# Second-layer sparse attention loop: pipeline deepened by one tile across the tensor, scalar and vector engines, with buffer rings resized

A Trainium2 kernel in raw Bass, reviewed for correctness before it was run.

## The reference

~~~python
import numpy as np
import jax
import jax.numpy as jnp
def _softmax(x, axis=-1):
    return jax.nn.softmax(x, axis=axis)
def _gelu(x):
    return jax.nn.gelu(x, approximate=True)
def _silu(x):
    return jax.nn.silu(x)
def _sigmoid(x):
    return jax.nn.sigmoid(x)
def _layernorm(x, axis=-1, eps=1e-05):
    m = jnp.mean(x, axis=axis, keepdims=True)
    v = jnp.var(x, axis=axis, keepdims=True)
    return (x - m) / jnp.sqrt(v + eps)
def _scatter_add(tgt, idx, src, axis=0):
    return tgt.at[idx].add(src)
def _segment_sum(src, seg, n):
    return jax.ops.segment_sum(src, seg, n)
kernel_name = 'mk_adj_preln_d2_adj_r2_7977ea'
def setup_inputs(seed: int=0):
    np.random.seed(seed)
    _w = jnp.asarray
    def _rec_inputs():
        import jax
        import jax.numpy as jnp
        _gk = jax.random.key(seed)
        x = -0.0005207 + 1.001 * jax.random.normal(jax.random.fold_in(_gk, 1), (8192, 128), jnp.float32)
        _a = jax.random.bernoulli(jax.random.fold_in(_gk, 2), 0.000976562, (8192, 8192))
        adj = _a.astype(jnp.int32)
        return (x, adj)
    x, adj = _rec_inputs()
    def _L0_gnn_setup():
        import jax, jax.numpy as jnp
        import numpy as np
        N, D, H = (4096, 128, 128)
        KEEP_RATIO = 0.5
        TEMP = 1.0
        COS_EPS = 0.0001
        NEG = -9000000000000000.0
        def _cos_normalize(x):
            n = jnp.linalg.norm(x, axis=-1, keepdims=True)
            return x / jnp.maximum(n, COS_EPS)
        key = jax.random.key(seed)
        k1, k2, k3, k4 = jax.random.split(key, 4)
        features = jax.random.normal(k1, (N, D), dtype=jnp.float32)
        adj = jax.random.randint(k2, (N, N), 0, 2, dtype=jnp.int32)
        Wq = jax.random.normal(k3, (H, D), dtype=jnp.float32) * 0.001
        Wk = jax.random.normal(k4, (H, D), dtype=jnp.float32) * 0.001
        return {'features': features, 'adj': adj, 'Wq': Wq, 'Wk': Wk}
    _L0_gnn_all = _L0_gnn_setup()
    _L0_gnn_in = {k: v for k, v in _L0_gnn_all.items() if k in ('Wq', 'Wk')}
    del _L0_gnn_all
    def _L1_gnn_setup():
        import jax, jax.numpy as jnp
        import numpy as np
        N = 4096
        D_IN = 128
        D_OUT = 128
        NEG_INF = -9000000000000000.0
        key = jax.random.key(seed)
        k1, k2, k3, k4 = jax.random.split(key, 4)
        node_features = jax.random.normal(k1, (N, D_IN), dtype=jnp.float32)
        adjacency_matrix = jax.random.randint(k2, (N, N), 0, 2, dtype=jnp.int32)
        W = jax.random.normal(k3, (D_OUT, D_IN), dtype=jnp.float32) / np.sqrt(D_IN)
        b_W = jnp.zeros((D_OUT,), dtype=jnp.float32)
        a_vec = jax.random.normal(k4, (2 * D_OUT,), dtype=jnp.float32) / np.sqrt(2 * D_OUT)
        b_a = jnp.zeros((1,), dtype=jnp.float32)
        return {'node_features': node_features, 'adjacency_matrix': adjacency_matrix, 'W': W, 'b_W': b_W, 'a_vec': a_vec, 'b_a': b_a}
    _L1_gnn_all = _L1_gnn_setup()
    _L1_gnn_in = {k: v for k, v in _L1_gnn_all.items() if k in ('W', 'b_W', 'a_vec', 'b_a')}
    del _L1_gnn_all
    return {'x': x, 'adj': adj, 'L0_gnn_Wq': _L0_gnn_in['Wq'], 'L0_gnn_Wk': _L0_gnn_in['Wk'], 'L1_gnn_W': _L1_gnn_in['W'], 'L1_gnn_b_W': _L1_gnn_in['b_W'], 'L1_gnn_a_vec': _L1_gnn_in['a_vec'], 'L1_gnn_b_a': _L1_gnn_in['b_a']}
def reference(x, adj, L0_gnn_Wq, L0_gnn_Wk, L1_gnn_W, L1_gnn_b_W, L1_gnn_a_vec, L1_gnn_b_a):
    import jax
    import jax.numpy as jnp
    def _L0_gnn_ref(features, adj, Wq, Wk):
        import jax, jax.numpy as jnp
        import numpy as np
        N, D, H = (4096, 128, 128)
        KEEP_RATIO = 0.5
        TEMP = 1.0
        COS_EPS = 0.0001
        NEG = -9000000000000000.0
        def _cos_normalize(x):
            n = jnp.linalg.norm(x, axis=-1, keepdims=True)
            return x / jnp.maximum(n, COS_EPS)
        Qn = _cos_normalize(features @ Wq.T)
        Kn = _cos_normalize(features @ Wk.T)
        raw_att = Kn @ Qn.T
        att = jnp.where(adj > 0, raw_att, NEG) * TEMP
        att = jax.nn.softmax(att, axis=1)
        prop_fea = att @ features
        adj_mask = (jnp.sum(adj, axis=1) > 0).astype(features.dtype)[:, None]
        prop_fea = adj_mask * prop_fea + (1.0 - adj_mask) * features
        return (1.0 - KEEP_RATIO) * prop_fea + KEEP_RATIO * features
    def _L1_gnn_ref(node_features, adjacency_matrix, W, b_W, a_vec, b_a):
        import jax, jax.numpy as jnp
        import numpy as np
        N = 4096
        D_IN = 128
        D_OUT = 128
        NEG_INF = -9000000000000000.0
        h = node_features @ W.T + b_W
        a1, a2 = (a_vec[:D_OUT], a_vec[D_OUT:])
        e = (h @ a1)[:, None] + (h @ a2)[None, :] + b_a[0]
        e = jnp.where(e > 0, e, 0.2 * e)
        scores = jnp.where(adjacency_matrix > 0, e, jnp.float32(NEG_INF))
        attention = jax.nn.softmax(scores, axis=1)
        h_prime = attention @ h
        return h_prime
    h = jnp.maximum(_layernorm(x, axis=-1), 0.0)
    x = x + _L0_gnn_ref(h, adj, L0_gnn_Wq, L0_gnn_Wk)
    h = jnp.maximum(_layernorm(x, axis=-1), 0.0)
    x = x + _L1_gnn_ref(h, adj, L1_gnn_W, L1_gnn_b_W, L1_gnn_a_vec, L1_gnn_b_a)
    return x
_drawn_inputs = setup_inputs
def setup_inputs(seed=0):
    import zlib
    import numpy as np
    out = dict(_drawn_inputs(seed))
    spreads = {'L1_gnn_b_W': (0.0, 0.1)}
    factors = {}
    for name, (base, spread) in spreads.items():
        noise = np.random.default_rng([zlib.crc32(name.encode()), seed]).standard_normal(out[name].shape)
        drawn = base * np.exp(spread * noise) if base else spread * noise
        out[name] = jnp.asarray(drawn.astype(out[name].dtype))
    for name, factor in factors.items():
        out[name] = (out[name] * factor).astype(out[name].dtype)
    return out
~~~

## The kernel before

This version passed the check below.

Parts that the change does not touch are left out, as marked.

~~~python
import concourse.bass as bass
from concourse import mybir
from contextlib import ExitStack
class Chain:
    def __init__(self, eng, sem):
        self.eng, self.sem, self.at, self.n = eng, sem, 0, 0
    def __call__(self, instruction):
        self.n += 1
        instruction.then_inc(self.sem, 1)
        self.eng.wait_ge(self.sem, self.at + self.n)
    def add(self, instruction):
        self.n += 1
        instruction.then_inc(self.sem, 1)
        return self.n
    def wait(self, n):
        self.eng.wait_ge(self.sem, self.at + n)
    def loop(self, i, first, per):
        self.start, self.first, self.per = self.at + self.n, first, per
        self.at, self.n = self.start + (i - first) * per, 0
    def ended(self, end):
        assert self.n == self.per, (self.n, self.per)
        self.at, self.n = self.start + (end - self.first) * self.per, 0
def peel(eng, link, first, end, body):
    before = link.n if link else 0
    body(first, True)
    per = link.n - before if link else 0
    with eng.Fori(first + 1, end) as i:
        if link:
# ... lines 29 to 32 left out
def adjacency_layers(nc, x, adj, wq, wk, w, b_w, a_vec, b_a, out):
    fp32, fp16, bf16, i32, fp8 = mybir.dt.float32, mybir.dt.float16, mybir.dt.bfloat16, mybir.dt.int32, mybir.dt.float8e4
    ALU, ACT, AX = mybir.AluOpType, mybir.ActivationFunctionType, mybir.AxisListType
    N, D = x.shape
    P = 128
    T = N // P
    PAIRS = T // 2
    TB = 4
    NB = T // TB
    BITS, POS = 16, 8
    WORDS = N // BITS
    HALF = WORDS // 2
    TOP = 16
    ROUNDS = 3
    ONE8 = 9
    EXP0 = 127 + POS
    assert HALF == 1 << POS and BITS + POS <= 24
    S, K = 24, 5
    QT, C = 8, 27
    NQ = T // QT
    SPAN = ((0, 4), (2, 8), (5, 11), (8, 14), (12, 18), (15, 21), (18, 24), (21, 27))
    GIVEN = (range(0, 4), range(4, 8), range(8, 11), range(11, 14), range(14, 18), range(18, 21), range(21, 24), range(24, 27))
    SETS = ((range(0, 2), range(2, 4)), (range(4, 6), range(6, 8)), (range(8, 11),), (range(11, 14),),
            (range(14, 16), range(16, 18)), (range(18, 21),), (range(21, 24),), (range(24, 27),))
    MOST, WIDE = 4, 6 * P
    SLOTS = K + MOST
    PAIRED = [(end - first) for first, end in SPAN]
    AT1, MASKS1 = 8, 10
    GR1, CR1 = 7, 28
    RN, ONE = D, D + 1
    ROW = D + 2
    CODE, ID, OFF, REC = D, D + S, D + S + 1, D + S + 2
    EPS, COS_EPS, LEAK, KEEP = 1e-5, 1e-4, 0.2, 0.5
    FAR = 1e38
    OUT = float(1 << 113)
    DENSE_FAR = 3e38
    RING, PIECE_BITS = 6, 4
    PIECE, PIECES = PIECE_BITS * WORDS, BITS // PIECE_BITS
    GR, CR, HR, DR = 5, 20, 8, 3
    LEAD = 3
    AHEAD = 2 * LEAD
    tab0 = nc.dram_tensor("tab0", (N + 1, ROW), fp32).ap()
    tab1 = nc.dram_tensor("tab1", (N + 1, ROW), fp32).ap()
    kp_tab = nc.dram_tensor("kp_tab", (N, D), fp32).ap()
    adj_t = adj.rearrange("(t p) c -> t p c", p=P)
    out_t = out.rearrange("(t p) c -> t p c", p=P)
    x_t = x.rearrange("(t p) c -> p t c", p=P)
    adj_b = adj.rearrange("(b p s) c -> b s p c", p=P, s=TB)
    out_b = out.rearrange("(b p s) c -> b s p c", p=P, s=TB)
    x_b = x.rearrange("(b p s) c -> p b s c", p=P, s=TB)
    def rows_of(tab, t, n):
        return tab[1 + t * P:1 + (t + n) * P, :].rearrange("(s p) c -> p s c", p=P)
    def block_rows_of(tab, t, n):
# ... lines 86 to 88 left out
    with ctx:
        def sb(name, shape, dt=fp32):
            return ctx.enter_context(nc.sbuf_tensor(name, shape, dt))
        def sem(name):
            return ctx.enter_context(nc.semaphore(name))
        ident, below, iota = sb("ident", [P, P]), sb("below", [P, P]), sb("iota", [P, WIDE], fp16)
        slot_at, shift = sb("slot_at", [P, S]), sb("shift", [P, QT])
        ones16 = sb("ones16", [1, P], bf16)
# ... lines 97 to 117 left out
        A_W = RING * PIECE + T * REC + (GR * K + CR) * ROW + CR * REC
        arena = sb("arena", [P, A_W])
        pos = [0]
        def take(n):
            pos[0] += n
            assert pos[0] <= A_W
            return arena[:, pos[0] - n:pos[0]]
        ring = [take(PIECE) for _ in range(RING)]
        owner = take(T * REC).rearrange("p (t c) -> p t c", t=T)
        g_at = pos[0]
        G = [take(K * ROW).rearrange("p (s c) -> p s c", s=K) for _ in range(GR)]
        Gc = take(CR * ROW).rearrange("p (s c) -> p s c", s=CR)
        Ec = take(CR * REC).rearrange("p (s c) -> p s c", s=CR)
        ring_i = [r.bitcast(i32) for r in ring]
        ring8 = [r.bitcast(fp8).rearrange("p (n b) -> p n b", b=4)[:, :, 0] for r in ring]
        pos[0] = g_at
        hst = [take(TB * ROW).rearrange("p (s c) -> p s c", s=TB) for _ in range(HR)]
        hT = [take(TB * D).rearrange("p (s c) -> p s c", s=TB) for _ in range(2)]
        assert pos[0] <= g_at + (GR * K + CR) * ROW
        prod = [sb(f"prod{p}", [P, SLOTS, D]) for p in range(2)]
        qksq = [prod[p][:, 0:2 * TB, :] for p in range(2)]
        wraw = prod[0][:, 0:3, :].rearrange("p s c -> p (s c)")
        diag = [sb(f"diag{p}", [P, K, D]) for p in range(DR)]
        brow = prod[0][0:1, 3:5, :].rearrange("p s c -> p (s c)")[:, 0:D + 1]
        Wc = sb("Wc", [P, 9, P])
        W = [[Wc[:, c, :] for c in range(6)],
             [*(Wc[:, c, :] for c in range(6, 9)), *(proj[:, c * D:(c + 1) * D] for c in range(3))]]
        meanb = Wc[:, 0, :]
        R = [sb(f"R{p}", [P, WIDE]) for p in range(2)]
# ... lines 147 to 159 left out
        FLAT = 4 * TOP
# ... lines 161 to 170 left out
        ps = [ctx.enter_context(nc.psum_tensor(f"ps{i}", [P, 512], fp32))[:, :] for i in range(8)]
# ... lines 172 to 208 left out
        def constants_gpsimd(pool):
            link = Chain(pool, s_cpool)
            link(nc.gpsimd.memset(ident[:, :], 0.0))
            nc.gpsimd.affine_select(out=ident[:, :], in_=ident[:, :], compare_op=ALU.not_equal,
                                    fill=1.0, base=0, pattern=[[-1, P]], channel_multiplier=1).then_inc(s_const, 1)
            nc.gpsimd.memset(column[:, :], 1.0).then_inc(s_const, 1)
# ... lines 215 to 218 left out
            nc.gpsimd.affine_select(out=below[:, :], in_=below[:, :], compare_op=ALU.is_ge,
                                    fill=1.0, base=0, pattern=[[-1, P]], channel_multiplier=1).then_inc(s_const, 1)
            nc.gpsimd.iota(iota[:, :], [[1, WIDE]], base=0, channel_multiplier=0,
                           allow_small_or_imprecise_dtypes=True).then_inc(s_const, 1)
            nc.gpsimd.iota(slot_at[:, :], [[1, S]], base=0, channel_multiplier=0,
# ... lines 224 to 232 left out
        CONSTANTS = 11
        def weights_tensor(pe):
            pe.wait_ge(s_const, 2)
            pe.wait_ge(s_w, 128)
            nc.tensor.transpose(ps[3][:, 0:D], wraw[:, 0:D], ident[:, :])
            nc.tensor.transpose(ps[3][:, D:2 * D], wraw[:, D:2 * D], ident[:, :])
            nc.tensor.matmul(ps[3][:, 2 * D:3 * D], wraw[:, D:2 * D], wraw[:, 0:D], start=True, stop=True).then_inc(s_wt, 1)
            nc.tensor.transpose(ps[7][:, 0:D], wraw[:, 2 * D:3 * D], ident[:, :])
            nc.tensor.matmul(ps[7][:, D:D + 2], wraw[:, 2 * D:3 * D], avec[:, :], start=True, stop=True)
            nc.tensor.matmul(ps[7][:, 2 * D:3 * D], column[0:1, 0:1].to_broadcast([1, P]), brow[0:1, 0:D], start=True, stop=True)
# ... lines 243 to 246 left out
        def constants_vector(dve, link):
# ... lines 248 to 260 left out
            for b in range(BITS):
                nc.vector.tensor_scalar(fold[:, b, :], ident[:, :], float(1 << (POS + b + ONE8)), None,
                                        ALU.mult).then_inc(s_cdve, 1)
        MADE = 2 + HR + 2 + QT + BITS
# ... lines 265 to 275 left out
        COPIED = 5
        class Second:
# ... lines 278 to 291 left out
            def scalar_root(self, act, i):
# ... lines 293 to 296 left out
                act.wait_ge(self.root, 2 * i + 1)
                nc.scalar.activation(root0[:, :], lnv[:, :], ACT.Exp, scale=-0.5).then_inc(self.root, 1)
            def vector_stats(self, dve, link, i):
                dve.wait_ge(self.root, 2 * i + 2)
# ... lines 301 to 308 left out
            def scalar_h(self, act, i):
# ... lines 310 to 312 left out
                for p in range(2):
                    t = 2 * i + p
                    last = nc.scalar.activation(h2[:, p, :], res[:, t, :], ACT.Relu, bias=nb_all[:, t:t + 1],
                                                scale=rstd_all[:, t:t + 1])
                    last.then_inc(self.h, 1)
            def tensor_tr(self, pe, i):
# ... lines 319 to 321 left out
                for p in range(2):
                    last = nc.tensor.transpose(second_ps[:, p * D:(p + 1) * D], h2[:, p, :], ident[:, :])
                last.then_inc(self.tr, 1)
            def scalar_hT(self, act, i):
                act.wait_ge(self.tr, i + 1)
                if i >= 1:
                    act.wait_ge(self.pr, i)
                nc.scalar.activation(hT2[:, :], second_ps[:, 0:2 * D], ACT.Copy,
                                     accum_out=hsum[:, i:i + 1]).then_inc(self.hT, 1)
            def tensor_pr(self, pe, i):
# ... lines 332 to 336 left out
            def scalar_rows(self, act, i):
# ... lines 338 to 340 left out
                got_ps = second_ps.rearrange("p (s c) -> p s c", s=2)
                nc.scalar.activation(tw[:, :, 0:D + 1], got_ps[:, :, 0:D + 1], ACT.Copy).then_inc(self.rows, 1)
                nc.scalar.activation(s1_all[:, 2 * i:2 * i + 2], got_ps[:, :, D + 1], ACT.Identity,
                                     bias=c0[:, :]).then_inc(self.rows, 1)
                act.wait_ge(self.rows, 2 * i + 2)
                act.dma_start(self.rows_at(tab1, 2 * i, 2), tw[:, :, :]).then_inc(self.stored, 16)
            def all_stored(self, eng):
                eng.wait_ge(self.stored, 16 * PAIRS)
        s_var, s_dev, s_n2, s_nrm = sem("t0_variances"), sem("t0_deviations"), sem("t0_norms2"), sem("t0_norms")
        s_ln, s_h, s_tr, s_hT = sem("t0_stats"), sem("t0_h"), sem("t0_transposed"), sem("t0_hT")
        s_qk, s_k, s_sq, s_rows, s_kp = sem("t0_qk"), sem("t0_k"), sem("t0_squares"), sem("t0_rows"), sem("t0_keys")
        s_tst, s_kc, s_res0 = [sem(f"t0_stored_{p}") for p in range(HR)], sem("t0_keys_copied"), sem("t0_residuals")
        s_free, s_n, s_off = sem("keys_free"), sem("spill_counts"), sem("spill_offsets")
        s_took = sem("spill_offsets_taken")
        s_R, s_E, s_Eev, s_idx = sem("owner_mask"), sem("owner_rows"), sem("owner_rows_copied"), sem("shared_idx_written")
        s_own, s_last = sem("own_idx_written"), sem("last_own_gathered")
        s_g = [[sem(f"{tag}_gathered_{q}") for q in range(GR)] for tag in ("own", "spill")]
        s_prod, s_red, s_ex = sem("l0_products"), sem("l0_scores"), sem("l0_weights")
        s_dg, s_W, s_pv, s_fin = sem("l0_diag"), sem("l0_spill_weights"), sem("l0_weighted"), sem("l0_finished")
        s_ch0, s_flagT, s_flag, s_miss = sem("l0_chain"), sem("flag_transposed"), sem("flag_set"), sem("flag_columns")
        second = Second("second", block_rows_of)
        pos[0] = 0
        R1 = [take(WIDE) for _ in range(4)]
        mask = [take(WIDE // 2).bitcast(bf16) for _ in range(MASKS1)]
        sc = [take(K + WIDE) for _ in range(2)]
        WT = [take(WIDE).rearrange("p (s c) -> p s c", c=P) for _ in range(2)]
        outb = [take(D) for _ in range(4)]
        assert pos[0] <= RING * PIECE
        pos[0] = g_at
        GO = [take(K * ROW).rearrange("p (s c) -> p s c", s=K) for _ in range(GR1)]
        GS = take(CR1 * ROW).rearrange("p (s c) -> p s c", s=CR1)
        rest = [h2[:, p, :] for p in range(2)]
        ends = cand[:, :, :, :].rearrange("p a r s -> p (a r s)")[:, 0:T].rearrange("p (q u) -> p q u", u=QT)
        assert pos[0] - g_at <= (GR * K + CR) * ROW + CR * REC
        negm, share = sb("negm", [P, 2]), sb("share", [P, 2])
        T_ps, WT_ps, out_ps = (ps[0], ps[7]), ps[2:4], ps[4:6]
        mean_ps = ps[5]
        s_taken = sem("l1_edge_scores_taken")
        s_hm, s_mean, s_ch1 = sem("mean_h"), sem("mean_row"), sem("l1_chain")
        s_R1 = sem("l1_owner_mask")
        s_go = [*s_g[0], *s_g[1][0:GR1 - GR]]
        go_before = [16 * K * len(range(q, T, GR)) for q in range(GR)]
        go_before[(T - 1) % GR] -= 16 * (K - 3)
        go_before += [16 * sum(len(GIVEN[t % QT]) for t in range(q, T, GR)) for q in range(GR)]
        s_gs = [sem(f"l1_spill_gathered_{u}") for u in range(QT)]
        s_T, s_sc, s_ex1, s_tr1 = sem("l1_edge_scores"), sem("l1_scores"), sem("l1_exp"), sem("l1_weights_transposed")
        s_WT, s_dg1, s_pv1, s_rows1 = sem("l1_spill_weights"), sem("l1_diag"), sem("l1_weighted"), sem("l1_rows")
        s_out = [sem(f"l1_stored_{q}") for q in range(4)]
        def span(t):
            first, end = SPAN[t % QT]
            return first, end - first
        def runs(t):
            g, n = C * (t // QT) + GIVEN[t % QT][0], len(GIVEN[t % QT])
            a = min(n, CR - g % CR)
            return [(0, a, g % CR)] + ([(a, n, 0)] if a < n else [])
        def shared(t, c):
            v = t if c in GIVEN[t % QT] else t - 1
            return v, K + c - GIVEN[v % QT][0], (C * (t // QT) + c) % CR
        def paired(t):
            return sum(PAIRED) * (t // QT) + sum(PAIRED[0:t % QT])
# ... lines 401 to 408 left out
        def masks1_scalar(act, t):
            first, n = span(t)
            r, m = R1[t % 4][:, 0:n * P], mask[t % MASKS1][:, 0:n * P]
            if t >= MASKS1:
                act.wait_ge(s_taken, 2 * (t - MASKS1 + 1))
            nc.scalar.activation(r, iota[:, 0:n * P], ACT.Abs, bias=middle[:, t:t + 1]).then_inc(s_R1, 1)
            act.wait_ge(s_R1, 2 * t + 1)
            nc.scalar.activation(m, r, ACT.Relu, bias=reach[:, t:t + 1], scale=OUT).then_inc(s_R1, 1)
        def lists_sync(sp):
            for t in range(T):
# ... lines 419 to 422 left out
        def lists_gpsimd(pool):
            second.all_stored(pool)
            for t in range(T):
                (h, u), q = divmod(t, QT), t % GR1
                if t >= GR1:
                    pool.wait_ge(s_pv1, t - GR1 + 1)
                for c in GIVEN[u]:
                    pool.indirect_dma_start(
                        out=GS[:, (C * h + c) % CR1, :], out_offset=None, in_=tab1,
                        in_offset=bass.IndirectOffsetOnAxis(ap=idx_shared[:, h, c:c + 1], axis=0),
                        bounds_check=None).then_inc(s_gs[u], 16)
                for s in range(K):
                    pool.indirect_dma_start(
                        out=GO[q][:, s, :], out_offset=None, in_=tab1,
                        in_offset=bass.IndirectOffsetOnAxis(ap=idx_own[:, t, s:s + 1], axis=0),
                        bounds_check=None).then_inc(s_go[q], 16)
        def lists_tensor(pe):
            pe.wait_ge(s_hm, 1)
            nc.tensor.matmul(mean_ps[:, 0:D], hmean[:, 0:1].to_broadcast([P, P]), wa[:, 0:D], start=True,
                             stop=True).then_inc(s_mean, 1)
            def edge_scores(t):
                (h, u), (first, n) = divmod(t, QT), span(t)
                pe.wait_ge(s_gs[u], 16 * len(GIVEN[u]) * (h + 1))
                if t >= 1:
                    pe.wait_ge(s_taken, 2 * t)
                for c in range(n):
                    last = nc.tensor.matmul(T_ps[c // 4][:, c % 4 * P:(c % 4 + 1) * P],
                                            GS[:, (C * h + first + c) % CR1, D:D + 1].to_broadcast([P, P]), ident[:, :],
                                            start=True, stop=True)
                last.then_inc(s_T, 1)
            def transposes(t):
                p, (first, n) = t % 2, span(t)
                pe.wait_ge(s_ex1, t + 1)
                if t >= 1:
                    pe.wait_ge(s_WT, 2 * t)
                for c in range(n):
                    last = nc.tensor.transpose(WT_ps[c // 4][:, c % 4 * P:(c % 4 + 1) * P],
                                               sc[p][:, K + c * P:K + (c + 1) * P], ident[:, :])
                last.then_inc(s_tr1, 1)
            def weighted(t):
                p, q, h, (first, n) = t % 2, t % GR1, t // QT, span(t)
                pe.wait_ge(s_dg1, t + 1)
                pe.wait_ge(s_WT, 2 * t + 2)
                if t >= 2:
                    pe.wait_ge(s_rows1, t - 1)
                for s in range(K + n):
                    lhs = diag[p][:, s, :] if s < K else WT[p][:, s - K, :]
                    rhs = GO[q][:, s, :] if s < K else GS[:, (C * h + first + s - K) % CR1, :]
                    last = nc.tensor.matmul(out_ps[p][:, 0:ROW], lhs, rhs, start=s == 0, stop=s == K + n - 1)
                last.then_inc(s_pv1, 1)
            edge_scores(0)
            edge_scores(1)
            for t in range(T):
                transposes(t)
                if t + 2 < T:
                    edge_scores(t + 2)
                weighted(t)
        def lists_scalar(act):
            def copy_weights(t):
                p, (first, n) = t % 2, span(t)
                act.wait_ge(s_tr1, t + 1)
                if t >= 2:
                    act.wait_ge(s_pv1, t - 1)
                for b in range(2):
                    m = min(n - 4 * b, 4)
                    if m > 0:
                        last = nc.scalar.copy(WT[p][:, 4 * b:4 * b + m, :],
                                              WT_ps[b][:, 0:m * P].rearrange("p (s c) -> p s c", s=m))
                        last.then_inc(s_WT, 1 if n > 4 else 2)
            def own_weights(t):
                p, (first, n) = t % 2, span(t)
                act.wait_ge(s_sc, t + 1)
                nc.scalar.activation(sc[p][:, 0:K + n * P], sc[p][:, 0:K + n * P], ACT.Exp,
                                     bias=negm[:, p:p + 1]).then_inc(s_ex1, 1)
                act.wait_ge(s_ex1, t + 1)
                if t >= 2:
                    act.wait_ge(s_pv1, t - 1)
                for s in range(K):
                    last = nc.scalar.activation(diag[p][:, s, :], ident[:, :], ACT.Copy, scale=sc[p][:, s:s + 1])
                last.then_inc(s_dg1, 1)
            for t in range(AT1):
                masks1_scalar(act, t)
            for t in range(T + 1):
                if t >= 1:
                    copy_weights(t - 1)
                if t < T:
                    own_weights(t)
                if t + AT1 < T:
                    masks1_scalar(act, t + AT1)
        def lists_vector(dve):
            link = Chain(dve, s_ch1)
            def finish(t):
                p = t % 2
                link(nc.vector.scalar_tensor_tensor(out=rest[p], in0=meanb[:, :], scalar=none_all[:, t:t + 1],
                                                    in1=res[:, t, :], op0=ALU.mult, op1=ALU.add))
                link.add(nc.vector.tensor_tensor(rest[p], rest[p], bias[:, :], ALU.add))
                dve.wait_ge(s_pv1, t + 1)
                d = share[:, p:p + 1]
                link(nc.vector.tensor_scalar(d, out_ps[p][:, ONE:ONE + 1], none_all[:, t:t + 1], None, ALU.add))
                link(nc.vector.reciprocal(d, d))
                link(nc.vector.tensor_tensor(d, d, some_all[:, t:t + 1], ALU.mult))
                if t >= 4:
                    dve.wait_ge(s_out[t % 4], 16 * (t // 4))
                nc.vector.scalar_tensor_tensor(out=outb[t % 4], in0=out_ps[p][:, 0:D], scalar=d, in1=rest[p],
                                               op0=ALU.mult, op1=ALU.add).then_inc(s_rows1, 1)
            dve.wait_ge(second.hT, PAIRS)
            nc.vector.tensor_reduce(hmean[:, :], hsum[:, :], AX.X, ALU.add).then_inc(s_hm, 1)
            dve.wait_ge(s_mean, 1)
            link(nc.vector.tensor_scalar(meanb[:, :], mean_ps[:, 0:D], 1.0 / N, None, ALU.mult))
            for t in range(T):
                p, q, (first, n) = t % 2, t % GR1, span(t)
                s1 = s1_all[:, t:t + 1]
                m = mask[t % MASKS1]
                dve.wait_ge(s_T, t + 1)
                dve.wait_ge(s_R1, 2 * t + 2)
                if t >= 2:
                    dve.wait_ge(s_tr1, t - 1)
                    dve.wait_ge(s_dg1, t - 1)
                link.wait(link.n)
                for b in range(2):
                    w = min(n - 4 * b, 4) * P
                    if w > 0:
                        a = K + 4 * b * P
                        last = nc.vector.scalar_tensor_tensor(out=sc[p][:, a:a + w], in0=T_ps[b][:, 0:w], scalar=s1,
                                                              in1=m[:, 4 * b * P:4 * b * P + w], op0=ALU.add, op1=ALU.subtract)
                        last.then_inc(s_taken, 1 if n > 4 else 2)
                dve.wait_ge(s_taken, 2 * t + 2)
                dve.wait_ge(s_go[q], go_before[q] + 16 * K * (t // GR1 + 1))
                link(nc.vector.tensor_scalar(sc[p][:, 0:K], GO[q][:, 0:K, D], s1, None, ALU.add))
                whole = sc[p][:, 0:K + n * P]
                link(nc.vector.scalar_tensor_tensor(out=whole, in0=whole, scalar=LEAK, in1=whole, op0=ALU.mult,
                                                    op1=ALU.max))
                link(nc.vector.tensor_reduce(negm[:, p:p + 1], whole, AX.X, ALU.max))
                nc.vector.tensor_scalar(negm[:, p:p + 1], negm[:, p:p + 1], -1.0, None, ALU.mult).then_inc(s_sc, 1)
                if t >= 2:
                    finish(t - 2)
            finish(T - 2)
            finish(T - 1)
        pos[0] = 0
        wide = take(N)
        e_d = take(N)
        adj_d = e_d.bitcast(i32)
        e_t = e_d.rearrange("p (t c) -> p t c", t=T)
        feat = take(T * ROW).rearrange("p (t c) -> p t c", t=T)
        e_c, pT = [take(512) for _ in range(2)], [take(512) for _ in range(2)]
        kT, own_d, out_d = take(D), take(D), take(D)
        CH = N // 512
        NL = 8
        class Dense:
            def __init__(self, tag, over):
                self.over = over
                self.feat, self.row = sem(f"{tag}_feat"), sem(f"{tag}_row")
                self.wide_ps, self.wide, self.adj = sem(f"{tag}_wide_ps"), sem(f"{tag}_wide"), sem(f"{tag}_adj")
                if over:
                    self.stored = sem(f"{tag}_stored")
                else:
                    self.x, self.own, self.kept = sem(f"{tag}_x"), sem(f"{tag}_own"), sem(f"{tag}_keys_kept")
                    self.k_ps, self.kT = sem(f"{tag}_k_ps"), sem(f"{tag}_kT")
                self.scores, self.exp, self.masked = sem(f"{tag}_scores"), sem(f"{tag}_exp"), sem(f"{tag}_masked")
                self.blocks, self.blocks_sb, self.summed = sem(f"{tag}_blocks"), sem(f"{tag}_blocks_sb"), sem(f"{tag}_summed")
                self.rows, self.chain = sem(f"{tag}_rows"), sem(f"{tag}_chain")
            def sync(self, sp):
                tab = tab1 if self.over else tab0
                if not self.over:
                    for b in range(NB):
# ... lines 588 to 599 left out
                def tile(t, first):
# ... lines 601 to 603 left out
                    if self.over:
                        sp.wait_ge(self.rows, t + 1)
                        sp.dma_start(out_t[bass.ds(t, 1)].rearrange("o p c -> (o p) c"), out_d).then_inc(self.stored, 16)
                    else:
                        sp.dma_start(own_d, kp_t[bass.ds(t, 1)].rearrange("o p c -> (o p) c")).then_inc(self.own, 16)
                peel(sp, None, 0, T, tile)
# ... lines 610 to 612 left out
            def tensor(self, pe):
                pe.wait_ge(self.row, 16 if self.over else NL)
                for c in range(CH):
                    if c >= 2:
                        pe.wait_ge(self.wide, c - 1)
                    if self.over:
                        last = nc.tensor.matmul(ps[c % 2], column[0:1, 0:1].to_broadcast([1, P]), e_d[0:1, c * 512:(c + 1) * 512], start=True, stop=True)
                    else:
                        for s in range(4):
                            last = nc.tensor.transpose(ps[c % 2][:, s * P:(s + 1) * P], e_t[:, 4 * c + s, :], ident[:, :])
                    last.then_inc(self.wide_ps, 1)
                pe.wait_ge(self.wide, CH)
                pe.wait_ge(self.feat, 16 * NL)
                def tile(t, first):
                    if not self.over:
                        pe.wait_ge(self.own, 16 * (t + 1))
                        nc.tensor.transpose(ps[7][:, 0:P], own_d, ident[:, :]).then_inc(self.k_ps, 1)
                        pe.wait_ge(self.kT, t + 1)
                        for c in range(CH):
# ... lines 632 to 643 left out
                    for c in range(CH):
                        pe.wait_ge(self.masked, t + 1 if self.over else CH * t + c + 1)
                        for s in range(4):
                            a = c * 512 + s * P
                            last = nc.tensor.transpose(ps[4 + c % 2][:, s * P:(s + 1) * P], e_d[:, a:a + P], ident[:, :])
                        last.then_inc(self.blocks, 1)
                        if c >= 1:
# ... lines 651 to 654 left out
            def scalar(self, act):
                def tile(t, first):
                    if self.over:
                        act.wait_ge(self.scores, t + 1)
                        nc.scalar.activation(e_d, e_d, ACT.Exp, bias=st[:, 1:2], accum_out=st[:, 4:5]).then_inc(self.masked, 1)
                    else:
                        for c in range(CH):
                            act.wait_ge(self.scores, CH * t + c + 1)
# ... lines 663 to 665 left out
                    for c in range(CH):
                        act.wait_ge(self.blocks, CH * t + c + 1)
                        if not first or c >= 2:
                            act.wait_ge(self.summed, CH * t + c - 1)
                        nc.scalar.copy(pT[c % 2], ps[4 + c % 2]).then_inc(self.blocks_sb, 1)
                peel(act, None, 0, T, tile)
                act.wait_ge(self.rows, T)
            def vector(self, dve):
# ... lines 674 to 708 left out
                def second_layer(t, first):
# ... lines 710 to 723 left out
                    nc.vector.scalar_tensor_tensor(out=out_d, in0=ps[6][:, 0:D], scalar=den_d, in1=row(res, t),
                                                   op0=ALU.mult, op1=ALU.add).then_inc(self.rows, 1)
                peel(dve, link, 0, T, second_layer if self.over else first_layer)
                dve.wait_ge(self.rows, T)
        dense0, dense1, redone = Dense("dense0", False), Dense("dense1", True), Second("redone", rows_of)
# ... lines 729 to 767 left out
        LAGS = ((12, 8), (24, 7), (36, 6), (48, 5), (T, 4))
# ... lines 769 to 779 left out
        with nc.Block() as block:
# ... lines 781 to 829 left out
            def _(pe):
                def transposes(b):
# ... lines 832 to 834 left out
                    for s in range(TB):
                        last = nc.tensor.transpose(ps[2 + 4 * (b % 2)][:, s * D:(s + 1) * D], hst[b % HR][:, s, 0:D],
                                                   ident[:, :])
                    last.then_inc(s_tr, 1)
                def project(b):
# ... lines 840 to 874 left out
                def owners(t):
# ... lines 876 to 878 left out
                    for g, chunks in enumerate(SETS[t % QT], sets(t)):
# ... lines 880 to 887 left out
                        last.then_inc(s_E, 1)
                def weighted(t):
                    p, q, n = t % 2, t % GR, PAIRED[t % QT]
                    pe.wait_ge(s_W, paired(t + 1))
# ... lines 892 to 897 left out
                    for s in range(K):
                        last = nc.tensor.matmul(pv_ps[p][:, 0:ROW], diag[t % DR][:, s, :], G[q][:, s, :], start=False,
                                                stop=s == K - 1)
                    last.then_inc(s_pv, 1)
                def weighted_last(t):
# ... lines 903 to 908 left out
                    for part, (a, b) in enumerate(((0, 3), (3, K))):
                        pe.wait_ge(s_dg, t + 1 + part)
                        for s in range(a, b):
                            last = nc.tensor.matmul(pv_ps[p][:, 0:ROW], diag[t % DR][:, s, :], G[q][:, s, :], start=False,
                                                    stop=s == K - 1)
                    last.then_inc(s_pv, 1)
# ... lines 915 to 935 left out
                for t in range(-1, T):
# ... lines 937 to 943 left out
                    if t >= 4:
                        weighted(t - 4)
                    if t in compacted:
                        offsets_after(compacted[t])
# ... lines 948 to 955 left out
                pe.wait_ge(s_miss, 1)
                nc.tensor.matmul(keys_ps[0][0:1, 0:P], st[:, 4:5], ident[:, :], start=True, stop=True).then_inc(s_flagT, 1)
                weighted(T - 4)
                second.tensor_pr(pe, PAIRS - 5)
                second.tensor_tr(pe, PAIRS - 4)
                weighted(T - 3)
                second.tensor_pr(pe, PAIRS - 4)
                weighted(T - 2)
                second.tensor_tr(pe, PAIRS - 3)
                second.tensor_pr(pe, PAIRS - 3)
# ... lines 966 to 971 left out
            def _(act):
                def relu(b):
# ... lines 974 to 977 left out
                    for s in range(TB):
                        t = TB * b + s
                        last = nc.scalar.activation(hst[b % HR][:, s, 0:D], res[:, t, :], ACT.Relu,
                                                    bias=nb_all[:, t:t + 1], scale=rstd_all[:, t:t + 1])
                    last.then_inc(s_h, 1)
                def copy_hT(b):
                    act.wait_ge(s_tr, b + 1)
                    if b >= 2:
                        act.wait_ge(s_k, b - 1)
                    nc.scalar.copy(hT[b % 2], ps[2 + 4 * (b % 2)].rearrange("p (s c) -> p s c", s=TB)).then_inc(s_hT, 1)
                def squares(b):
                    for f in range(2):
# ... lines 990 to 1001 left out
                def masks(t):
# ... lines 1003 to 1008 left out
                    act.wait_ge(s_R, 3 * t + 1)
                    nc.scalar.activation(r, r, ACT.Relu, bias=reach[:, t:t + 1], scale=OUT).then_inc(s_R, 1)
                    act.wait_ge(s_R, 3 * t + 2)
                    nc.scalar.activation(r, r, ACT.Relu, bias=1.0, scale=-1.0).then_inc(s_R, 1)
                def copy_owners(t):
                    if t >= GR:
# ... lines 1015 to 1048 left out
                def diags(t):
                    act.wait_ge(s_ex, t + 1)
                    if t >= DR:
                        act.wait_ge(s_pv, t - DR + 1)
                    for s in range(K):
                        last = nc.scalar.activation(diag[t % DR][:, s, :], ident[:, :], ACT.Copy, scale=weight[t % 4][:, s:s + 1])
# ... lines 1055 to 1059 left out
                def deviations(b):
# ... lines 1061 to 1063 left out
                    nc.scalar.activation(deviation[b % 4][:, :], mv[b % 8][:, :, 1], ACT.Sqrt, bias=eps_kept[:, :],
                                         scale=KEEP ** -2).then_inc(s_dev, 1)
                def norms(b):
                    act.wait_ge(s_n2, b + 1)
# ... lines 1068 to 1127 left out
                def last_diags(t, first, end, n):
                    act.wait_ge(s_ex, t + n)
                    act.wait_ge(s_pv, t - DR + 1)
                    for s in range(first, end):
                        last = nc.scalar.activation(diag[t % DR][:, s, :], ident[:, :], ACT.Copy, scale=weight[t % 4][:, s:s + 1])
# ... lines 1133 to 1161 left out
            def _(dve):
# ... lines 1163 to 1311 left out
                def spill_weights(t):
# ... lines 1313 to 1316 left out
                    for j in range(PAIRED[t % QT]):
                        v, s, e = shared(t, SPAN[t % QT][0] + j)
                        nc.vector.tensor_scalar(W[p][j], iota[:, p * P:(p + 1) * P], Ec[:, e, ID:ID + 1],
                                                weight[v % 4][:, s:s + 1], ALU.is_equal, ALU.mult).then_inc(s_W, 1)
                def finish(t):
                    p = t % 2
                    dve.wait_ge(s_pv, t + 1)
# ... lines 1324 to 1427 left out
_INS = ['x', 'adj', 'L0_gnn_Wq', 'L0_gnn_Wk', 'L1_gnn_W', 'L1_gnn_b_W', 'L1_gnn_a_vec', 'L1_gnn_b_a']
_OUTS = [((8192, 128), 'float32')]
def kernel(**inputs):
# ... lines 1431 to 1436 left out
    for name in _INS:
        a = _np.ascontiguousarray(inputs[name])
        arrays[f"in_{name}_dram"] = a
        args.append(nc.dram_tensor(f"in_{name}_dram", a.shape, _mybir.dt.from_np(a.dtype), kind="ExternalInput").ap())
    for i, (shape, dtype) in enumerate(_OUTS):
        dt = _mybir.dt.from_np(_np.dtype(dtype))
        args.append(nc.dram_tensor(f"out_{i}_dram", shape, dt, kind="ExternalOutput").ap())
# ... lines 1444 to 1447 left out
~~~

## The change

The change lets the second graph layer run with one more tile in flight. Scores and transposed weights get three buffers, the transposes alternate between two PSUM bank pairs, and the diagonal weights use all three `diag` buffers. The tensor engine issues `weighted(t - 1)` after the transposes of tile t, the scalar engine issues the exponential ahead of the previous tile's weight copy, and the vector engine finishes a tile three trips later. The own-row gather ring grows from seven to eight tiles so that the gathers can run further ahead.

~~~diff
--- before.py
+++ after.py
@@ -57,9 +57,9 @@
     MOST, WIDE = 4, 6 * P
     SLOTS = K + MOST
     PAIRED = [(end - first) for first, end in SPAN]
     AT1, MASKS1 = 8, 10
-    GR1, CR1 = 7, 28
+    GR1, CR1 = 8, 28
     RN, ONE = D, D + 1
     ROW = D + 2
     CODE, ID, OFF, REC = D, D + S, D + S + 1, D + S + 2
     EPS, COS_EPS, LEAK, KEEP = 1e-5, 1e-4, 0.2, 0.5
@@ -361,20 +361,20 @@
         second = Second("second", block_rows_of)
         pos[0] = 0
         R1 = [take(WIDE) for _ in range(4)]
         mask = [take(WIDE // 2).bitcast(bf16) for _ in range(MASKS1)]
-        sc = [take(K + WIDE) for _ in range(2)]
-        WT = [take(WIDE).rearrange("p (s c) -> p s c", c=P) for _ in range(2)]
+        sc = [take(K + WIDE) for _ in range(3)]
+        WT = [take(WIDE).rearrange("p (s c) -> p s c", c=P) for _ in range(3)]
         outb = [take(D) for _ in range(4)]
         assert pos[0] <= RING * PIECE
         pos[0] = g_at
         GO = [take(K * ROW).rearrange("p (s c) -> p s c", s=K) for _ in range(GR1)]
         GS = take(CR1 * ROW).rearrange("p (s c) -> p s c", s=CR1)
         rest = [h2[:, p, :] for p in range(2)]
         ends = cand[:, :, :, :].rearrange("p a r s -> p (a r s)")[:, 0:T].rearrange("p (q u) -> p q u", u=QT)
         assert pos[0] - g_at <= (GR * K + CR) * ROW + CR * REC
-        negm, share = sb("negm", [P, 2]), sb("share", [P, 2])
-        T_ps, WT_ps, out_ps = (ps[0], ps[7]), ps[2:4], ps[4:6]
+        negm, share = sb("negm", [P, 3]), sb("share", [P, 2])
+        T_ps, WT_ps, out_ps = (ps[0], ps[7]), (ps[2:4], (ps[1], ps[6])), ps[4:6]
         mean_ps = ps[5]
         s_taken = sem("l1_edge_scores_taken")
         s_hm, s_mean, s_ch1 = sem("mean_h"), sem("mean_row"), sem("l1_chain")
         s_R1 = sem("l1_owner_mask")
@@ -450,24 +450,24 @@
                                             GS[:, (C * h + first + c) % CR1, D:D + 1].to_broadcast([P, P]), ident[:, :],
                                             start=True, stop=True)
                 last.then_inc(s_T, 1)
             def transposes(t):
-                p, (first, n) = t % 2, span(t)
+                first, n = span(t)
                 pe.wait_ge(s_ex1, t + 1)
-                if t >= 1:
-                    pe.wait_ge(s_WT, 2 * t)
+                if t >= 2:
+                    pe.wait_ge(s_WT, 2 * (t - 1))
                 for c in range(n):
-                    last = nc.tensor.transpose(WT_ps[c // 4][:, c % 4 * P:(c % 4 + 1) * P],
-                                               sc[p][:, K + c * P:K + (c + 1) * P], ident[:, :])
+                    last = nc.tensor.transpose(WT_ps[t % 2][c // 4][:, c % 4 * P:(c % 4 + 1) * P],
+                                               sc[t % 3][:, K + c * P:K + (c + 1) * P], ident[:, :])
                 last.then_inc(s_tr1, 1)
             def weighted(t):
                 p, q, h, (first, n) = t % 2, t % GR1, t // QT, span(t)
                 pe.wait_ge(s_dg1, t + 1)
                 pe.wait_ge(s_WT, 2 * t + 2)
                 if t >= 2:
                     pe.wait_ge(s_rows1, t - 1)
                 for s in range(K + n):
-                    lhs = diag[p][:, s, :] if s < K else WT[p][:, s - K, :]
+                    lhs = diag[t % DR][:, s, :] if s < K else WT[t % 3][:, s - K, :]
                     rhs = GO[q][:, s, :] if s < K else GS[:, (C * h + first + s - K) % CR1, :]
                     last = nc.tensor.matmul(out_ps[p][:, 0:ROW], lhs, rhs, start=s == 0, stop=s == K + n - 1)
                 last.then_inc(s_pv1, 1)
             edge_scores(0)
@@ -475,41 +475,45 @@
             for t in range(T):
                 transposes(t)
                 if t + 2 < T:
                     edge_scores(t + 2)
-                weighted(t)
+                if t >= 1:
+                    weighted(t - 1)
+            weighted(T - 1)
         def lists_scalar(act):
             def copy_weights(t):
-                p, (first, n) = t % 2, span(t)
+                first, n = span(t)
                 act.wait_ge(s_tr1, t + 1)
-                if t >= 2:
-                    act.wait_ge(s_pv1, t - 1)
+                if t >= 3:
+                    act.wait_ge(s_pv1, t - 2)
                 for b in range(2):
                     m = min(n - 4 * b, 4)
                     if m > 0:
-                        last = nc.scalar.copy(WT[p][:, 4 * b:4 * b + m, :],
-                                              WT_ps[b][:, 0:m * P].rearrange("p (s c) -> p s c", s=m))
+                        last = nc.scalar.copy(WT[t % 3][:, 4 * b:4 * b + m, :],
+                                              WT_ps[t % 2][b][:, 0:m * P].rearrange("p (s c) -> p s c", s=m))
                         last.then_inc(s_WT, 1 if n > 4 else 2)
-            def own_weights(t):
-                p, (first, n) = t % 2, span(t)
+            def exps1(t):
+                p, (first, n) = t % 3, span(t)
                 act.wait_ge(s_sc, t + 1)
                 nc.scalar.activation(sc[p][:, 0:K + n * P], sc[p][:, 0:K + n * P], ACT.Exp,
                                      bias=negm[:, p:p + 1]).then_inc(s_ex1, 1)
+            def own_weights(t):
                 act.wait_ge(s_ex1, t + 1)
-                if t >= 2:
-                    act.wait_ge(s_pv1, t - 1)
+                if t >= DR:
+                    act.wait_ge(s_pv1, t - DR + 1)
                 for s in range(K):
-                    last = nc.scalar.activation(diag[p][:, s, :], ident[:, :], ACT.Copy, scale=sc[p][:, s:s + 1])
+                    last = nc.scalar.activation(diag[t % DR][:, s, :], ident[:, :], ACT.Copy, scale=sc[t % 3][:, s:s + 1])
                 last.then_inc(s_dg1, 1)
             for t in range(AT1):
                 masks1_scalar(act, t)
-            for t in range(T + 1):
+            for t in range(T):
+                exps1(t)
                 if t >= 1:
                     copy_weights(t - 1)
-                if t < T:
-                    own_weights(t)
+                own_weights(t)
                 if t + AT1 < T:
                     masks1_scalar(act, t + AT1)
+            copy_weights(T - 1)
         def lists_vector(dve):
             link = Chain(dve, s_ch1)
             def finish(t):
                 p = t % 2
@@ -529,16 +533,16 @@
             nc.vector.tensor_reduce(hmean[:, :], hsum[:, :], AX.X, ALU.add).then_inc(s_hm, 1)
             dve.wait_ge(s_mean, 1)
             link(nc.vector.tensor_scalar(meanb[:, :], mean_ps[:, 0:D], 1.0 / N, None, ALU.mult))
             for t in range(T):
-                p, q, (first, n) = t % 2, t % GR1, span(t)
+                p, q, (first, n) = t % 3, t % GR1, span(t)
                 s1 = s1_all[:, t:t + 1]
                 m = mask[t % MASKS1]
                 dve.wait_ge(s_T, t + 1)
                 dve.wait_ge(s_R1, 2 * t + 2)
-                if t >= 2:
-                    dve.wait_ge(s_tr1, t - 1)
-                    dve.wait_ge(s_dg1, t - 1)
+                if t >= 3:
+                    dve.wait_ge(s_tr1, t - 2)
+                    dve.wait_ge(s_dg1, t - 2)
                 link.wait(link.n)
                 for b in range(2):
                     w = min(n - 4 * b, 4) * P
                     if w > 0:
@@ -553,12 +557,12 @@
                 link(nc.vector.scalar_tensor_tensor(out=whole, in0=whole, scalar=LEAK, in1=whole, op0=ALU.mult,
                                                     op1=ALU.max))
                 link(nc.vector.tensor_reduce(negm[:, p:p + 1], whole, AX.X, ALU.max))
                 nc.vector.tensor_scalar(negm[:, p:p + 1], negm[:, p:p + 1], -1.0, None, ALU.mult).then_inc(s_sc, 1)
-                if t >= 2:
-                    finish(t - 2)
-            finish(T - 2)
-            finish(T - 1)
+                if t >= 3:
+                    finish(t - 3)
+            for t in range(T - 3, T):
+                finish(t)
         pos[0] = 0
         wide = take(N)
         e_d = take(N)
         adj_d = e_d.bitcast(i32)
~~~

## The check

The check is the build for the chip, then a run in the instruction-level simulator with its race detector on. The run must end, and the outputs must be finite and agree with the reference within bounds. The ways it can end:

A. it passes
B. a data race: two accesses to the same memory (SBUF, PSUM or DRAM) that nothing orders, a PSUM bank conflict among them
C. a semaphore race: a wait that different increments can meet, or an increment or clear that is not ordered with a wait and can change what the wait sees
D. deadlock or hang: instructions wait on each other for ever, whether the build finds the cycle, the simulator stops, or the run times out
E. NaN or inf turns up in an output or on the way
F. wrong values: finite, but they differ from the reference by more than the check allows
G. a read of memory that was never written or still holds another tile's data, or an access out of bounds
H. the build refuses the kernel: no space, an operand or instruction that the hardware rules do not allow, or a check of the builder such as low-precision accumulation
I. the chip stops the program with an error

## The review, before the run

**Space.** The low arena region takes 4·768 + 10·384 + 3·773 + 3·768 + 4·128 = 12047 words, against `RING * PIECE` = 12288. The gather region takes 8·5·130 + 28·130 = 8840 words, against 45·130 + 20·154 = 8930. Both asserts hold.

**`sc` and `negm`, three deep.** Tile t overwrites what tile t-3 left. The vector engine waits `s_tr1 >= t - 2` and `s_dg1 >= t - 2`, which cover the transposes, the exponential and the `diag` scaling of t-3. Safe.

**`WT` and `diag`, three deep.** `copy_weights` waits `s_pv1 >= t - 2`. `own_weights` waits `t - DR + 1`, the same count. Both mean that `weighted(t-3)` is done. Safe.

**`WT_ps`, two bank pairs.** `transposes(t)` waits `s_WT >= 2 * (t - 1)`, so the copy of t-2 is done. `s_WT` rises by 2 per tile whether n is 4 or 6. Outside the dense arm of `either`, banks 1 and 6 are otherwise used only by earlier phases, which the row stores and gathers put before this loop. Safe.

**`out_ps`.** `weighted(t)` waits `s_rows1 >= t - 1`, so `finish(t-2)` is done. That finish runs in vector trip t+1 and needs `weighted(t-2)`. Safe.

**Deadlock.** The tensor order is E0 E1 T0 E2 T1 E3 W0 T2 E4 W1 and so on. E(t+2) needs vector trip t+1 to take its scores. That trip follows `finish(t-3)`, and W(t-3) is already issued. W(t-1) needs `copy_weights(t-1)`, which follows `exps1(t)`, which needs nothing from the tensor engine later than E(t). The tail closes with `copy_weights(T - 1)`, `weighted(T - 1)` and three finishes. No cycle found.

**`s_go` with eight entries.** It is five `own` plus three `spill` semaphores. `go_before` has ten entries, so index 7 exists. A later increment cannot satisfy an earlier wait, because tile t+8 is gathered only after W(t).

**The `GS` ring is the place that deserves the least trust.** `lists_gpsimd` has one wait per tile, `pool.wait_ge(s_pv1, t - GR1 + 1)`, and it guards `GO[q]` and `GS` together. With `GR1` = 7 it meant that W(t-7) was done; with 8 it means only W(t-8). `CR1` stays at 28, while C = 27 chunks arrive every eight tiles and neighbouring tiles share chunks through `SPAN`.

Take t = 8 (h = 1, u = 0). The wait is `s_pv1 >= 1`, so only W(0) is done. `GIVEN[0]` is chunks 0 to 3, which go to slots (27 + c) % 28 = 27, 0, 1, 2. Slot 2 still holds chunk 2 of h = 0. `SPAN[1]` is (2, 8), so `weighted(1)` reads that slot through `GS[:, (C * h + first + s - K) % CR1, :]`. Nothing orders W(1) before the gather: the pool has no other wait in this loop, and W(1) signals only through the second `s_pv1` increment. E(1) is ordered, since it precedes W(0) on the tensor engine; W(1) is not.

The pattern recurs. At t = 9, chunks 6 and 7 land on old chunks 5 and 6, last read by W(2), while the pool waits only for W(1). The live range from the span start of t-7 to the given end of t is 29 or 30 chunks for u = 0 to 6. With the old wait it was at most 27, which fitted in 28.

Thirty slots would need 5200 + 3900 = 9100 words, which the region does not hold. Slow gathers may hide the overwrite in time, but they do not order the two accesses. A detector that follows semaphores should report the gather's write against the matmul's read.

**Numerics.** The formulas are unchanged, and `share`, `rest` and `outb` keep their indices and chains.

Chances: A 5%, B 86%, C 2%, D 2%, E 0.5%, F 2%, G 1%, H 1%, I 0.5%.

Forecast: B

## The result

The version failed with a data race.

~~~text
RaceCondition: Single-core race (core 0)
WRITE(arena) without proper synchronization with prior op READ(arena) which is PE instruction #2597, but this WRITE is only synchronized with PE instructions through #2579. The current op is SDMA packets on SWDGE queue 0 (qPoolDynamic) engines 0,1,2,3,4,5,6,7,8,9,10,11,12,13,14,15 (#606 on engine 0).
Prior Instruction I-9139 :  PE Matmult out=[dt.float32@ps5_set:[[512, 128], [1, 130]]] in=[dt.float32@arena_set+27604:[[31074, 128], [1, 130]], dt.float32@arena_set+9999:[[31074, 128], [1, 128]]] start_tensor_calc=False stop_tensor_calc=False tile_size=(128, 128) tile_position=(0, 0) 
Current Instruction I-2938 :  PL DMACopy out=[dt.float32@arena_set+27604:[[31074, 128], [1, 130]]] in=[dt.float32@tab1_set:[[130, 8193], [1, 130]], dt.int32@idx_shared_set+30:[[216, 128], [1, 1]], R[Pool_last_index_2936]] queue=qPoolDynamic mode=Copy oob_is_err=True cce_op=AluOpType.bypass single_packet=False ant_dge_precooked=False  update:S[l1_spill_gathered_0]+=16
~~~

## The repair

A later version passed the same check. Against the failing version:

~~~diff
--- before.py
+++ after.py
@@ -420,28 +420,30 @@
                 sp.dma_start(out_b[t // TB, t % TB], outb[t % 4]).then_inc(s_out[t % 4], 16)
             for q in range(4):
                 sp.wait_ge(s_out[q], 16 * (T // 4))
         def lists_gpsimd(pool):
             second.all_stored(pool)
             for t in range(T):
                 (h, u), q = divmod(t, QT), t % GR1
                 if t >= GR1:
                     pool.wait_ge(s_pv1, t - GR1 + 1)
+                for s in range(K):
+                    pool.indirect_dma_start(
+                        out=GO[q][:, s, :], out_offset=None, in_=tab1,
+                        in_offset=bass.IndirectOffsetOnAxis(ap=idx_own[:, t, s:s + 1], axis=0),
+                        bounds_check=None).then_inc(s_go[q], 16)
+                if t >= QT - 1:
+                    pool.wait_ge(s_pv1, t - QT + 2)
                 for c in GIVEN[u]:
                     pool.indirect_dma_start(
                         out=GS[:, (C * h + c) % CR1, :], out_offset=None, in_=tab1,
                         in_offset=bass.IndirectOffsetOnAxis(ap=idx_shared[:, h, c:c + 1], axis=0),
                         bounds_check=None).then_inc(s_gs[u], 16)
-                for s in range(K):
-                    pool.indirect_dma_start(
-                        out=GO[q][:, s, :], out_offset=None, in_=tab1,
-                        in_offset=bass.IndirectOffsetOnAxis(ap=idx_own[:, t, s:s + 1], axis=0),
-                        bounds_check=None).then_inc(s_go[q], 16)
         def lists_tensor(pe):
             pe.wait_ge(s_hm, 1)
             nc.tensor.matmul(mean_ps[:, 0:D], hmean[:, 0:1].to_broadcast([P, P]), wa[:, 0:D], start=True,
                              stop=True).then_inc(s_mean, 1)
             def edge_scores(t):
                 (h, u), (first, n) = divmod(t, QT), span(t)
                 pe.wait_ge(s_gs[u], 16 * len(GIVEN[u]) * (h + 1))
                 if t >= 1:
                     pe.wait_ge(s_taken, 2 * t)
~~~

## Which parts matter

Each of these was run through the same check:

- only the part of the repair at lines 429 to 429 (from `for c in GIVEN[u]:`) of the failing version: failed with a data race ("RaceCondition: Single-core race (core 0) / WRITE(arena) without proper synchronization with prior op WRITE(arena) that updates own_gathered_0 to 1056, but this WRITE only waited on own_gathered_0 >= 1040. Both are SDMA packets (numbered per (queue, engine) ring, over the whole run, in the order their producers registered them): prior is packets on SWDGE queue 0 (qPoolDynamic) engines 0,1,2,3,4,5,6,7,8,9,10,11,12,13,14,15 (#536 on engine 0); current is packets on SWDGE queue 0 (qPoolDynamic) engines 0,1,2,3,4,5,6,7,8,9,10,11,12,13,14,15 (#545 on engine 0)")
- only the part of the repair at lines 434 to 438 (from `for s in range(K):`) of the failing version: deadlocked ("DeadlockException: Deadlock detected! / simulate(): machine quiescent with 26 timeline(s) still parked — deadlock: /   core 0 I-14050: parked on SemWait { wait: SyncWait { sync_type: semaphore, id: 201, ant_name: Some("l1_scores"), wait_mode: sem_ge_imm, wait_value: Some(1), wait_reg: None }, receive_overhead_ns: 8 }")

## Why

**The fault.** The change sets `GR1, CR1 = 8, 28`. `lists_gpsimd` has a single wait per tile, `pool.wait_ge(s_pv1, t - GR1 + 1)`. It stands before both gathers, so it guards the `GO` ring, which has GR1 buffers, and also the `GS` ring, whose size stayed at 28. With GR1 = 7 the wait meant that weighted(t-7) was done. With 8 it means only weighted(t-8).

**Arithmetic for `GS`.** Suppose weighted(t-7) is still unfinished. The live chunks then run from the start of `SPAN` for t-7 to the end of `GIVEN` for t. That is 29 or 30 chunks for t % 8 = 0 to 6, and 27 for 7. After the old wait the most was 27, which fits 28 slots.

**The message, counted out.**
- The current DMA indexes `idx_shared_set+30`. Rows of `idx_shared` hold 8·27 = 216 words, so this is h = 1, c = 3, tile 8. Its slot is (27 + 3) % 28 = 2.
- `g_at` is 12288 + 64·154 = 22144. `GS` starts 5200 words later, at 27344, and slot 2 is at 27604, as printed.
- The prior matmul's other operand is at 9999, which is `WT[1]` (9231 + 768), and its output is `ps5`, the odd half of `out_ps`. In weighted(1), s = 5 takes chunk 2, the first of `SPAN[1]` = (2, 8), from slot 2.
- Weighted(0) is followed on the tensor engine by six transposes of tile 2, six edge-score matmuls of tile 4 and five own matmuls of tile 1. If weighted(0) ends at #2579, the next matmul is #2579 + 6 + 6 + 5 + 1 = #2597, as printed.
- Chunks c = 0 to 2 of tile 8 go to slot 27, not yet used, and to slots 0 and 1, last read by weighted(0). So c = 3 is the first gather that can race.

**What removes it.** The repair adds `if t >= QT - 1:` with `pool.wait_ge(s_pv1, t - QT + 2)` directly before the `GIVEN` loop. At t = 8 it asks for 2, so weighted(1) is done. In general it requires weighted(t-7), which restores the bound of 27. This is a cure, because the overwrite now follows its last reader through a semaphore.

Moving the own gathers ahead of that wait does not bear on the race. It lets them issue after the weaker wait that suits `GO`; behind the new wait they would gain nothing from the eighth buffer. `GR1` = 8 and the deeper pipeline stay in the version that passed.

**The partial runs.** Neither isolates the wait, because the move of the own loop is split across the two parts.
- The first part adds the early own loop and the wait but keeps the old loop, so each tile's own rows are gathered twice. Gather #536 is followed by four more own gathers and four shared ones, and #545 writes the first own slot of tile 0 again. `go_before[0]` is 16·5·13 = 1040, and #536 raises the semaphore to 1056. That write-against-write race comes at tile 0, so tile 8 was never tested.
- The second part only deletes the old loop, so no own rows are gathered in this layer. Vector trip 0 waits for `s_go[0]` to reach 1040 + 80 = 1120, ahead of its increment of `s_sc`. The scalar engine's `exps1(0)` waits for `s_sc` >= 1, the `l1_scores` wait printed, and never gets it.

**Not settled.** The wait alone, with the old gather order, was not run; nor was the move without the wait, which would leave tile 8 behind weighted(0) only. A one-line repair that makes the single guard use 7 instead of `GR1` was not run either.

## On a chip

Possibly: the Trainium skill's page "Trainium Architecture — The Big Picture" says that the engines run in parallel and synchronise only through semaphores, and no semaphore wait here orders the gather's write behind the matmul's read. If the gather lands first, `weighted(1)` multiplies the weights of one chunk with the rows of another and gives finite wrong sums. How often the timing would allow it is not shown.

## The review in hindsight

The review was right, and its deciding step was to notice that "one wait per tile" guards "`GO[q]` and `GS` together" and then to recompute the `GS` bound with the new `GR1`. It named tile 8, slot 2 and `weighted(1)`, which are the gather and the read in the tool's message. The live-range figures (29 or 30 against 27) hold when recomputed.

One small gap is in the deadlock paragraph. It says that "E(t+2) needs vector trip t+1 to take its scores" and leaves out that `edge_scores` also waits on `s_gs`, behind the pool's own wait. That path closes too: the gather for tile t+2 waits for `weighted(t-6)`, which the tensor engine issues earlier. The forecast does not depend on it.

## What to carry to other kernels

When a ring's size constant changes, find every wait computed from that constant and list all the buffers each such wait protects, not only the ring being resized. For a second ring behind the same wait, recompute the span from the oldest unfinished reader's first element to the newest write, and compare it with that ring's slots. If the rings need different depths, give each its own wait, placed directly before the writes it guards.
